# Vector-engine reordering around the layer-norm waits, and extra dummy matmuls between the tensor engine's attention steps

A Trainium2 kernel in raw Bass, reviewed for correctness before it was run.

## The reference

~~~python
import numpy as np
import jax
import jax.numpy as jnp
def _softmax(x, axis=-1):
    return jax.nn.softmax(x, axis=axis)
def _gelu(x):
    return jax.nn.gelu(x, approximate=True)
def _silu(x):
    return jax.nn.silu(x)
def _sigmoid(x):
    return jax.nn.sigmoid(x)
def _layernorm(x, axis=-1, eps=1e-05):
    m = jnp.mean(x, axis=axis, keepdims=True)
    v = jnp.var(x, axis=axis, keepdims=True)
    return (x - m) / jnp.sqrt(v + eps)
def _scatter_add(tgt, idx, src, axis=0):
    return tgt.at[idx].add(src)
def _segment_sum(src, seg, n):
    return jax.ops.segment_sum(src, seg, n)
kernel_name = 'mk_vit_tower_d1_tok_img1024_r4_a7ff59'
def setup_inputs(seed: int=0):
    np.random.seed(seed)
    _w = jnp.asarray
    def _rec_inputs():
        import jax
        import jax.numpy as jnp
        _rk = jax.random.key(seed)
        x = -0.000222058 + 0.999998 * jax.random.normal(jax.random.fold_in(_rk, 1), (64, 3, 64, 64), jnp.float32)
        return x
    x = _rec_inputs()
    def _L0_tok_setup():
        import jax, jax.numpy as jnp
        import numpy as np
        P = 16
        C = 3
        D = 256
        def _patchify(x, p):
            B, Cc, H, W = x.shape
            gh, gw = (H // p, W // p)
            x = x.reshape(B, Cc, gh, p, gw, p)
            x = x.transpose(0, 2, 4, 1, 3, 5)
            return x.reshape(B, gh * gw, Cc * p * p)
        key = jax.random.key(seed)
        k1, k2, k3, k4, k5 = jax.random.split(key, 5)
        patch_dim = C * P * P
        s1 = 1.0 / np.sqrt(patch_dim)
        s2 = 1.0 / np.sqrt(D)
        return {'x': jax.random.normal(k1, (32, C, 128, 128), dtype=jnp.float32), 'W1': jax.random.uniform(k2, (patch_dim, D), jnp.float32, -s1, s1), 'b1': jax.random.uniform(k3, (D,), jnp.float32, -s1, s1), 'W2': jax.random.uniform(k4, (D, D), jnp.float32, -s2, s2), 'b2': jax.random.uniform(k5, (D,), jnp.float32, -s2, s2)}
    _L0_tok_all = _L0_tok_setup()
    _L0_tok_in = {k: v for k, v in _L0_tok_all.items() if k in ('W1', 'b1', 'W2', 'b2')}
    del _L0_tok_all
    def _L0_attn_setup():
        import jax, jax.numpy as jnp
        import numpy as np
        import math
        B_SZ, L, D, S = (4, 1024, 256, 64)
        def _blelloch_exclusive_scan(a, b):
            def combine(p, q):
                pa, pb = p
                qa, qb = q
                return (pa * qa, pa * qb + pb)
            _, b_inc = jax.lax.associative_scan(combine, (a, b), axis=1)
            return jnp.concatenate([jnp.zeros_like(b_inc[:, :1]), b_inc[:, :-1]], axis=1)
        key = jax.random.key(seed)
        k0, k1, k2, k3 = jax.random.split(key, 4)
        x = jax.random.normal(k0, (B_SZ, L, D), dtype=jnp.float32)
        B_w = jax.random.normal(k1, (S, D), dtype=jnp.float32) * (1.0 / math.sqrt(D))
        C_w = jax.random.normal(k2, (D, S), dtype=jnp.float32) * (1.0 / math.sqrt(S))
        gate_w = jax.random.normal(k3, (D, D), dtype=jnp.float32) * (1.0 / math.sqrt(D))
        gate_b = jnp.zeros((D,), dtype=jnp.float32)
        log_decay = jnp.full((D,), math.log(0.9), dtype=jnp.float32)
        return {'x': x, 'B_w': B_w, 'C_w': C_w, 'gate_w': gate_w, 'gate_b': gate_b, 'log_decay': log_decay}
    _L0_attn_all = _L0_attn_setup()
    _L0_attn_in = {k: v for k, v in _L0_attn_all.items() if k in ('B_w', 'C_w', 'gate_w', 'gate_b', 'log_decay')}
    del _L0_attn_all
    def _L0_ffn_setup():
        import jax, jax.numpy as jnp
        import numpy as np
        key = jax.random.key(seed)
        ks = jax.random.split(key, 6)
        B, L, D, E = (4, 512, 256, 4)
        H = 4 * D
        x = jax.random.normal(ks[0], (B, L, D), dtype=jnp.float32)
        rW1 = jax.random.normal(ks[1], (D, 2 * D), dtype=jnp.float32) * (2.0 / D) ** 0.5
        rb1 = jnp.zeros((2 * D,), dtype=jnp.float32)
        rW2 = jax.random.normal(ks[2], (2 * D, E), dtype=jnp.float32) * (2.0 / (2 * D)) ** 0.5
        rb2 = jnp.zeros((E,), dtype=jnp.float32)
        We1 = jax.random.normal(ks[3], (E, D, H), dtype=jnp.float32) * (2.0 / D) ** 0.5
        be1 = jnp.zeros((E, H), dtype=jnp.float32)
        We2 = jax.random.normal(ks[4], (E, H, D), dtype=jnp.float32) * (2.0 / H) ** 0.5
        be2 = jnp.zeros((E, D), dtype=jnp.float32)
        return {'x': x, 'rW1': rW1, 'rb1': rb1, 'rW2': rW2, 'rb2': rb2, 'We1': We1, 'be1': be1, 'We2': We2, 'be2': be2}
    _L0_ffn_all = _L0_ffn_setup()
    _L0_ffn_in = {k: v for k, v in _L0_ffn_all.items() if k in ('rW1', 'rb1', 'rW2', 'rb2', 'We1', 'be1', 'We2', 'be2')}
    del _L0_ffn_all
    return {'x': x, 'L0_tok_W1': _L0_tok_in['W1'], 'L0_tok_b1': _L0_tok_in['b1'], 'L0_tok_W2': _L0_tok_in['W2'], 'L0_tok_b2': _L0_tok_in['b2'], 'L0_attn_B_w': _L0_attn_in['B_w'], 'L0_attn_C_w': _L0_attn_in['C_w'], 'L0_attn_gate_w': _L0_attn_in['gate_w'], 'L0_attn_gate_b': _L0_attn_in['gate_b'], 'L0_attn_log_decay': _L0_attn_in['log_decay'], 'L0_ffn_rW1': _L0_ffn_in['rW1'], 'L0_ffn_rb1': _L0_ffn_in['rb1'], 'L0_ffn_rW2': _L0_ffn_in['rW2'], 'L0_ffn_rb2': _L0_ffn_in['rb2'], 'L0_ffn_We1': _L0_ffn_in['We1'], 'L0_ffn_be1': _L0_ffn_in['be1'], 'L0_ffn_We2': _L0_ffn_in['We2'], 'L0_ffn_be2': _L0_ffn_in['be2']}
def reference(x, L0_tok_W1, L0_tok_b1, L0_tok_W2, L0_tok_b2, L0_attn_B_w, L0_attn_C_w, L0_attn_gate_w, L0_attn_gate_b, L0_attn_log_decay, L0_ffn_rW1, L0_ffn_rb1, L0_ffn_rW2, L0_ffn_rb2, L0_ffn_We1, L0_ffn_be1, L0_ffn_We2, L0_ffn_be2):
    import jax
    import jax.numpy as jnp
    def _L0_tok_ref(x, W1, b1, W2, b2):
        import jax, jax.numpy as jnp
        import numpy as np
        P = 16
        C = 3
        D = 256
        def _patchify(x, p):
            B, Cc, H, W = x.shape
            gh, gw = (H // p, W // p)
            x = x.reshape(B, Cc, gh, p, gw, p)
            x = x.transpose(0, 2, 4, 1, 3, 5)
            return x.reshape(B, gh * gw, Cc * p * p)
        patches = _patchify(x, P)
        h = jax.nn.silu(jnp.einsum('blk,kd->bld', patches, W1) + b1)
        return jnp.einsum('bld,de->ble', h, W2) + b2
    def _L0_attn_ref(x, B_w, C_w, gate_w, gate_b, log_decay):
        import jax, jax.numpy as jnp
        import numpy as np
        import math
        B_SZ, L, D, S = (4, 1024, 256, 64)
        def _blelloch_exclusive_scan(a, b):
            def combine(p, q):
                pa, pb = p
                qa, qb = q
                return (pa * qa, pa * qb + pb)
            _, b_inc = jax.lax.associative_scan(combine, (a, b), axis=1)
            return jnp.concatenate([jnp.zeros_like(b_inc[:, :1]), b_inc[:, :-1]], axis=1)
        Bu = jnp.einsum('bld,sd->bls', x, B_w)
        Bu_proj = jnp.einsum('bls,ds->bld', Bu, C_w)
        decay = jax.nn.sigmoid(log_decay)
        a = jnp.broadcast_to(decay, Bu_proj.shape)
        h = _blelloch_exclusive_scan(a, Bu_proj)
        gate = jax.nn.sigmoid(jnp.einsum('bld,ed->ble', x, gate_w) + gate_b)
        return gate * h
    def _L0_ffn_ref(x, rW1, rb1, rW2, rb2, We1, be1, We2, be2):
        import jax, jax.numpy as jnp
        import numpy as np
        E = We1.shape[0]
        top_k = min(2, E)
        rh = jax.nn.gelu(x @ rW1 + rb1, approximate=False)
        router_logits = rh @ rW2 + rb2
        router_probs = jax.nn.softmax(router_logits, axis=-1)
        expert_weights, expert_indices = jax.lax.top_k(router_probs, top_k)
        one_hot = jax.nn.one_hot(expert_indices, E, dtype=x.dtype)
        token_mask = one_hot.sum(axis=2)
        combine_w = (one_hot * expert_weights[..., None]).sum(axis=2)
        out = jnp.zeros_like(x)
        for e in range(E):
            xi = x * token_mask[..., e:e + 1]
            h = jax.nn.gelu(xi @ We1[e] + be1[e], approximate=False)
            yo = h @ We2[e] + be2[e]
            out = out + yo * combine_w[..., e:e + 1]
        return out
    h = _L0_tok_ref(x, L0_tok_W1, L0_tok_b1, L0_tok_W2, L0_tok_b2)
    h = h + _L0_attn_ref(_layernorm(h, axis=-1), L0_attn_B_w, L0_attn_C_w, L0_attn_gate_w, L0_attn_gate_b, L0_attn_log_decay)
    h = h + _L0_ffn_ref(_layernorm(h, axis=-1), L0_ffn_rW1, L0_ffn_rb1, L0_ffn_rW2, L0_ffn_rb2, L0_ffn_We1, L0_ffn_be1, L0_ffn_We2, L0_ffn_be2)
    return h
_drawn_inputs = setup_inputs
def setup_inputs(seed=0):
    import zlib
    import numpy as np
    out = dict(_drawn_inputs(seed))
    spreads = {'L0_attn_gate_b': (0.0, 0.1),
     'L0_attn_log_decay': (-0.10536051541566849, 0.2),
     'L0_ffn_rb1': (0.0, 0.1),
     'L0_ffn_rb2': (0.0, 0.1),
     'L0_ffn_be1': (0.0, 0.1),
     'L0_ffn_be2': (0.0, 0.1)}
    factors = {}
    for name, (base, spread) in spreads.items():
        noise = np.random.default_rng([zlib.crc32(name.encode()), seed]).standard_normal(out[name].shape)
        drawn = base * np.exp(spread * noise) if base else spread * noise
        out[name] = jnp.asarray(drawn.astype(out[name].dtype))
    for name, factor in factors.items():
        out[name] = (out[name] * factor).astype(out[name].dtype)
    return out
~~~

## The kernel before

This version passed the check below.

Parts that the change does not touch are left out, as marked.

~~~python
import concourse.bass as bass
from concourse import mybir
TOKENS, D, KP, S, R, E, HID = 1024, 256, 768, 64, 512, 4, 1024
SEQ = 16
P = 128
G = TOKENS // P
HT = TOKENS // 2
DC, KC, RC, HC = D // P, KP // P, R // P, HID // P
TOPK = 2
NT = (TOPK * TOKENS + E * (P - 1)) // P
NTP = NT + 1
EPS = 1e-5
C_IDENT, C_IOTA, C_TRI, C_ONES = 0, 128, 256, 384
C_THR19 = 512
C_IOTA20 = C_THR19 + NT
C_THR8 = C_IOTA20 + NTP
C_TOK1 = C_THR8 + G
C_PAD = C_TOK1 + G
C_ORDER = C_PAD + 1
C_RESET = C_ORDER + E * 2 * E
C_NEGHALF = C_RESET + E * G
C_COLS = C_NEGHALF + G
V_B1, V_GB, V_LD, V_RB1, V_RW2 = 0, DC, 2 * DC, 3 * DC, 3 * DC + RC
V_COLS = V_RW2 + RC * E
def tower(nc, xT, w1, w2, b2, bw, cw, gw, rw1, rb2, we1, be1, we2, be2, vecs, consts, out):
    f32, f32r, i32 = mybir.dt.float32, mybir.dt.float32r, mybir.dt.int32
    ALU = mybir.AluOpType
    ACT = mybir.ActivationFunctionType
    AX = mybir.AxisListType
    BASE = 16512
    KB = 1024
# ... lines 32 to 46 left out
    bu_lo = place("bu_lo", [TOKENS], 76, f32r)
    scan_out = place("scan_out", [DC, TOKENS], 80)
    gate = place("gate", [DC, TOKENS], 88)
    carry = place("carry", [HT], 142)
    powers = place("powers", [DC, SEQ], 207.25)
    rh_hi = place("rh_hi", [4, HT], 128, f32r)
    rh_raw = place("rh_raw", [4, HT], 136)
# ... lines 54 to 95 left out
    CH = 168.75
# ... lines 97 to 106 left out
    RT = 152.75
# ... lines 108 to 137 left out
    xn_rows = nc.dram_tensor("xn_rows", [TOKENS, D], f32, kind="Internal").ap()
    bank = [nc.alloc_psum_tensor(f"bank{i}", [P, 512], f32) for i in range(8)]
    def sem(name):
        return nc.alloc_semaphore(name)
# ... lines 142 to 168 left out
    ident = cst[:, C_IDENT:C_IDENT + P]
    def half(k):
        return slice(k * HT, (k + 1) * HT)
    def rows(g):
# ... lines 173 to 175 left out
    RB = (4, 5, 1)
    FULL = range(4, 18)
    with nc.Block() as block:
        @block.sync
        def _(sp):
            for k in range(KC):
                sp.dma_start(x_raw[:, k, half(0)], xT[k, :, half(0)]).then_inc(x_in[k], 16)
                sp.dma_start(w1_raw[:, k, :], w1[k * P:(k + 1) * P, :]).then_inc(x_in[k], 16)
            sp.dma_start(w2_raw[:, :, :], w2.rearrange("(c p) n -> p c n", p=P)).then_inc(w2_in, 16)
            for k in range(KC):
                sp.dma_start(x_raw[:, k, half(1)], xT[k, :, half(1)]).then_inc(x_in[KC + k], 16)
            sp.dma_start(b2_bc[:, :], b2.partition_broadcast(P)).then_inc(cst_in, 16)
            sp.dma_start(cst[:, :], consts[:, :]).then_inc(cst_in, 16)
# ... lines 189 to 202 left out
            for k in range(2):
                gs = slice(4 * k, 4 * k + 4)
                sp.wait_ge(h2_ok, 2 * (k + 1))
                sp.dma_start(out[half(k), :].rearrange("(g p) n -> p g n", p=P), h[:, gs, :]).then_inc(h2_stored, 16)
                sp.wait_ge(xn_v_ok, 4 + 2 * (k + 1))
                sp.wait_ge(xn_a_ok, 4 + 2 * (k + 1))
                sp.dma_start(xn_rows[half(k), :].rearrange("(g p) n -> p g n", p=P), xn[:, gs, :]).then_inc(xn_stored, 16)
            sp.wait_ge(rh_used, 2 * RC)
            sp.dma_start(be1_bc[:, :, :], be1.partition_broadcast(P)).then_inc(be_in, 16)
# ... lines 212 to 272 left out
        def _(act):
# ... lines 274 to 278 left out
            def x_high(hf, k):
                n = hf * KC + k
                act.wait_ge(x_in[n], 32 if hf == 0 else 16)
                if hf == 0:
                    nc.scalar.activation(w1_hi[:, k, :], w1_raw[:, k, :], ACT.Copy)
                hi_part(x_hi[:, k, half(hf)], x_raw[:, k, half(hf)], x_hi_ok)
            def silu(k, oc):
                act.wait_ge(embed_done, k * DC + oc + 1)
                b = bank[k * DC + oc]
                nc.scalar.activation(h1_raw[:, oc, half(k)], b[:, :], ACT.Silu, bias=vec[:, V_B1 + oc:V_B1 + oc + 1])
                nc.scalar.activation(h1_hi[:, oc, half(k)], b[:, :], ACT.Silu,
                                     bias=vec[:, V_B1 + oc:V_B1 + oc + 1]).then_inc(silu_done, 1)
            def w1e_high(e, c):
                act.wait_ge(w1e_in[e], 16)
                hi_part(w1e_hi[:, e, c], w1e_raw[:, e, c], w1e_hi_ok)
            def w2e_high(e, part):
                s = slice(4 * part, 4 * part + 4)
                act.wait_ge(w2e_in[e], 16)
                hi_part(w2e_hi[:, e, s], w2e_raw[:, e, s], w2e_hi_ok)
            def normalise(n):
                act.wait_ge(shift_ok, n + 1)
                for g in range(4 * (n % 2) + 2, 4 * (n % 2) + 4):
                    nc.scalar.activation(xn[:, g, :], h[:, g, :], ACT.Identity, bias=shift[:, g:g + 1],
                                         scale=rstd[:, g:g + 1]).then_inc(xn_a_ok, 1)
            def xT_high(n):
                for c in range(DC):
                    act.wait_ge(xnT_done, n * DC + c + 1)
                    hi_part(xT_hi[:, c, half(n % 2)], bank[(n % 2) * DC + c][:, :], xT_hi_ok)
            def bu_high(k):
                act.wait_ge(bu_done, k + 1)
                hi_part(bu_hi[:, half(k)], bank[2 * k][:, :], bu_hi_ok)
            def gates(k, oc):
                act.wait_ge(gate_done, k * DC + oc + 1)
                nc.scalar.activation(gate[:, oc, half(k)], bank[4 + 2 * k + oc][:, :], ACT.Sigmoid,
                                     bias=vec[:, V_GB + oc:V_GB + oc + 1]).then_inc(gate_ok, 1)
            def router(n):
# ... lines 315 to 345 left out
            silu(1, 1)
            normalise(0)
            xT_high(0)
            table(ACT.Sigmoid)
# ... lines 350 to 354 left out
            w1e_high(1, 0)
            normalise(1)
            xT_high(1)
            w1e_high(1, 1)
# ... lines 359 to 364 left out
            w1e_high(3, 0)
            normalise(2)
            w1e_high(3, 1)
            xT_high(2)
# ... lines 369 to 371 left out
            router(1)
            normalise(3)
            router(2)
            xT_high(3)
# ... lines 376 to 378 left out
            act.wait_ge(rh_used, RC)
            nc.scalar.activation(logitsT[0:2 * E, half(0)], bank[0][0:2 * E, :], ACT.Copy).then_inc(logitsT_ok, 1)
            router(6)
            router(7)
            act.wait_ge(rh_used, 2 * RC)
            nc.scalar.activation(logitsT[0:2 * E, half(1)], bank[2][0:2 * E, :], ACT.Copy).then_inc(logitsT_ok, 1)
            act.wait_ge(shifted_ok, 2)
            nc.scalar.activation(ex[:, :, :], lg[:, :, :], ACT.Exp).then_inc(exp_ok, 1)
# ... lines 387 to 402 left out
            def weigh(j, par, first):
# ... lines 404 to 406 left out
                nc.scalar.activation(y_w[:, par, :], y[:, par, :], ACT.Copy,
                                     scale=slot_w[:, bass.ds(j, 1)]).then_inc(yw_ok, 1)
            def step(i, par, lo=True):
                if lo or i + 1 < NT:
                    xg_high(i + 1, 1 - par)
# ... lines 412 to 415 left out
            xg_high(2, 0)
            gelu(0, 0, True)
            xg_high(3, 1)
            gelu(1, 1, True)
            weigh(0, 0, True)
            xg_high(4, 0)
            gelu(2, 0, False)
            weigh(1, 1, True)
            with act.Fori(FULL.start, FULL.stop, 2) as i:
                step(i, 0)
                step(i + 1, 1)
            for i in range(FULL.stop, NT + 2):
                if i - 1 < NT:
                    gelu(i - 1, (i - 1) % 2, False)
                weigh(i - 2, i % 2, False)
        @block.vector
        def _(dve):
            steps = [0]
            V = nc.vector
            def then(ins):
                steps[0] += 1
                ins.then_inc(dve_step, 1)
                dve.wait_ge(dve_step, steps[0])
            def lo_part(dst, src, hi, done):
                V.tensor_tensor(dst, src, bf(hi), ALU.subtract).then_inc(done, 1)
            V.memset(zero[:, :], 0.0).then_inc(zero_ok, 1)
            then(V.memset(carry[:, :], 1.0))
            V.memset(carry[:, :].rearrange("p (b t) -> p b t", t=SEQ)[:, :, 0:1], 0.0)
            V.memset(bf(rw2_st[:, :, :]), 0.0).then_inc(rw2_ok, 1)
            then(V.memset(powers[:, :, :], 1.0))
            def x_low(hf, k):
                dve.wait_ge(x_hi_ok, hf * KC + k + 1)
                if hf == 0:
                    V.tensor_tensor(w1_lo[:, k, :], w1_raw[:, k, :], bf(w1_hi[:, k, :]), ALU.subtract)
                lo_part(x_lo[:, k, half(hf)], x_raw[:, k, half(hf)], x_hi[:, k, half(hf)], x_ok)
            def h1_low(k):
                for oc in range(DC):
                    dve.wait_ge(silu_done, k * DC + oc + 1)
                    lo_part(h1_lo[:, oc, half(k)], h1_raw[:, oc, half(k)], h1_hi[:, oc, half(k)], h1_ok)
            def normalise(n, meanwhile=None):
                k = n % 2
                gs = range(4 * k, 4 * k + 4)
                for g in gs:
                    last = V.bn_stats(stats[:, g, :], h[:, g, :])
                then(last)
                for g in gs:
                    last = V.bn_aggr(mv[:, g, :], stats[:, g, :])
                then(last)
                V.tensor_scalar(veps[:, 4 * k:4 * k + 4], mv[:, 4 * k:4 * k + 4, 1], EPS, None,
                                ALU.add).then_inc(veps_ok, 1)
                if meanwhile:
                    meanwhile()
                dve.wait_ge(rstd_ok, n + 1)
                V.scalar_tensor_tensor(shift[:, 4 * k:4 * k + 4], mv[:, 4 * k:4 * k + 4, 0], -1.0,
                                       rstd[:, 4 * k:4 * k + 4], ALU.mult, ALU.mult).then_inc(shift_ok, 1)
                for g in gs[0:2]:
                    V.tensor_scalar(xn[:, g, :], h[:, g, :], mv[:, g, 0:1], rstd[:, g:g + 1], ALU.subtract,
                                    ALU.mult).then_inc(xn_v_ok, 1)
            def xT_low(n):
                k = n % 2
                for c in range(DC):
                    dve.wait_ge(xT_hi_ok, n * DC + c + 1)
                    lo_part(xT_lo[:, c, half(k)], bank[k * DC + c][:, :], xT_hi[:, c, half(k)], xT_ok)
            def embedded(k):
                for g in range(4 * k, 4 * k + 4):
                    dve.wait_ge(tok_done, g + 1)
                    V.tensor_tensor(h[:, g, :], bank[4 + g % 4][:, 0:D], b2_bc[:, :], ALU.add).then_inc(h_ok, 1)
                dve.wait_ge(h_ok, 4 * (k + 1))
            def bu_low(k):
                dve.wait_ge(bu_hi_ok, k + 1)
                lo_part(bu_lo[:, half(k)], bank[2 * k][:, :], bu_hi[:, half(k)], bu_ok)
            def attend(k, oc):
                n = k * DC + oc
                dve.wait_ge(c_done, n + 1)
                gv = gate[:, oc, half(k)].rearrange("p (b t) -> p b t", t=SEQ)
                sv = scan_out[:, oc, half(k)].rearrange("p (b t) -> p b t", t=SEQ)
                then(V.tensor_tensor(sv, bank[2 * k + 1 - oc][:, :].rearrange("p (b t) -> p b t", t=SEQ),
                                     powers[:, oc, :].unsqueeze(1).broadcast_to([P, HT // SEQ, SEQ]), ALU.mult))
                then(V.tensor_tensor_scan(scan_out[:, oc, half(k)], carry[:, :], scan_out[:, oc, half(k)], 0.0,
                                          ALU.mult, ALU.add))
                dve.wait_ge(gate_ok, n + 1)
                V.tensor_tensor(gv[:, :, 1:SEQ], gv[:, :, 1:SEQ], sv[:, :, 0:SEQ - 1], ALU.mult)
                V.memset(gv[:, :, 0:1], 0.0).then_inc(attn_ok, 1)
            def residual(k):
                for b in range(2 * k, 2 * k + 2):
                    dve.wait_ge(attnT_done, b + 1)
                    pair = h[:, 2 * b:2 * b + 2, :].rearrange("p g n -> p (g n)")
                    V.tensor_tensor(pair, bank[4 + b][:, :], pair, ALU.add).then_inc(h2_ok, 1)
                dve.wait_ge(h2_ok, 2 * (k + 1))
            def rh_low(n):
                dve.wait_ge(rh_hi_ok, n + 1)
                lo_part(rh_lo[:, n % 4, :], rh_raw[:, n % 4, :], rh_hi[:, n % 4, :], rh_ok)
            for k in range(KC):
                x_low(0, k)
            dve.wait_ge(decay_ok, 1)
            for c in range(DC):
                V.tensor_tensor_scan(powers[:, c, 1:SEQ], decay[:, c:c + 1].broadcast_to([P, SEQ - 1]),
                                     carry[:, 1:2].broadcast_to([P, SEQ - 1]), 1.0, ALU.mult, ALU.mult)
            x_low(1, 0)
            dve.wait_ge(wsm_hi_ok, 1)
            lo_part(w2_lo[:, :, :], w2_raw[:, :, :], w2_hi[:, :, :], wsm_ok)
            x_low(1, 1)
            x_low(1, 2)
            x_low(1, 3)
            h1_low(0)
            x_low(1, 4)
            x_low(1, 5)
            dve.wait_ge(cst_in, 32)
            embedded(0)
            normalise(0)
            dve.wait_ge(wsm_hi_ok, 5)
            lo_part(rw2_st[:, :, E:2 * E], vec[:, V_RW2:V_RW2 + RC * E].rearrange("p (c e) -> p c e", e=E),
                    rw2_st[:, :, 0:E], wsm_ok)
            lo_part(bw_st[:, :, S:2 * S], bw_raw[:, :, :], bw_st[:, :, 0:S], wsm_ok)
            lo_part(gw_lo[:, :, :], gw_raw[:, :, :], gw_hi[:, :, :], wsm_ok)
            lo_part(cw_lo[:, :], cw_raw[:, :], cw_hi[:, :], wsm_ok)
            h1_low(1)
            xT_low(0)
            embedded(1)
            bu_low(0)
            normalise(1)
            attend(0, 0)
            xT_low(1)
            attend(0, 1)
            bu_low(1)
            residual(0)
            normalise(2)
            attend(1, 0)
            attend(1, 1)
            xT_low(2)
            residual(1)
            normalise(3, lambda: rh_low(0))
            rh_low(1)
            rh_low(2)
            xT_low(3)
            for n in range(3, 2 * RC):
                rh_low(n)
            def mark(ins):
                steps[0] += 1
                ins.then_inc(dve_step, 1)
                return steps[0]
            def up(ap, n):
                return ap.unsqueeze(2).broadcast_to([P, ap.shape[1], n])
            def lead(ap, n):
                return ap.unsqueeze(1).broadcast_to([P, n, ap.shape[1]])
            def ge(ap):
                return ap.rearrange("p e g -> p g e")
            flat = lambda t: t[:, :, :].rearrange("p e g -> p (e g)")
            def choose(k):
                s = slice(4 * k, 4 * k + 4)
                n = 4
                dve.wait_ge(logits_done, k + 1)
                parts = bank[6 + k][:, 0:G * 2 * E].rearrange("p (g e) -> p g e", e=2 * E)[:, s]
                then(V.tensor_tensor(lg[:, s, :], parts[:, :, 0:E], lead(rb2_bc[:, :], n), ALU.add))
                then(V.tensor_tensor(lg[:, s, :], parts[:, :, E:2 * E], lg[:, s, :], ALU.add))
                pj = lg[:, s, :].unsqueeze(2).broadcast_to([P, n, E, E])
                pe_ = lg[:, s, :].unsqueeze(3).broadcast_to([P, n, E, E])
                V.tensor_tensor(beats[:, s, :, 0, :], pj, pe_, ALU.is_gt)
                compared = mark(V.tensor_tensor(beats[:, s, :, 1, :], pj, pe_, ALU.is_ge))
                topped = mark(V.tensor_reduce(lmax[:, s], lg[:, s, :], AX.X, ALU.max))
                dve.wait_ge(dve_step, compared)
                b4 = beats[:, s, :, :, :].rearrange("p g e k j -> p g (e k j)")
                masked = mark(V.tensor_tensor(b4, b4, lead(cst[:, C_ORDER:C_ORDER + 2 * E * E], n), ALU.mult))
                dve.wait_ge(dve_step, topped)
                V.tensor_tensor(lg[:, s, :], lg[:, s, :], up(lmax[:, s], E), ALU.subtract).then_inc(shifted_ok, 1)
                dve.wait_ge(dve_step, masked)
                then(V.tensor_reduce(rank[:, s, :], beats[:, s, :, :, :].rearrange("p g e k j -> p g e (k j)"), AX.X,
                                     ALU.add))
                then(V.tensor_scalar(ge(mask[:, :, s]), rank[:, s, :], TOPK - 0.5, None, ALU.is_lt))
            choose(0)
            choose(1)
            V.tensor_tensor_scan(flat(incl), cst[:, C_RESET:C_RESET + E * G], flat(mask), 0.0, ALU.mult,
                                 ALU.add).then_inc(mask_ok, 1)
            dve.wait_ge(exp_ok, 1)
            then(V.tensor_reduce(lsum[:, :], ex[:, :, :], AX.X, ALU.add))
            then(V.reciprocal(lrec[:, :], lsum[:, :]))
            V.tensor_tensor(pr[:, :, :], ex[:, :, :], up(lrec[:, :], E), ALU.mult)
            V.memset(tstart[:, 0:1], 0.0)
            dve.wait_ge(counts_done, 1)
            then(V.tensor_tensor(full[:, :, :], up(bank[3][:, E:2 * E], G), lead(cst[:, C_THR8:C_THR8 + G], E),
                                 ALU.is_gt))
            then(V.tensor_reduce(ntile[:, :], full[:, :, :], AX.X, ALU.add))
            then(V.tensor_tensor_scan(tstart[:, 1:E], cst[:, C_ONES:C_ONES + E - 1], ntile[:, 0:E - 1], 0.0, ALU.mult,
                                      ALU.add))
            then(V.scalar_tensor_tensor(base[:, :], tstart[:, :], float(P), bank[3][:, 0:E], ALU.mult, ALU.add))
            then(V.tensor_tensor(incl[:, :, :], incl[:, :, :], up(base[:, :], G), ALU.add))
            then(V.tensor_tensor(selpos[:, :, :], incl[:, :, :], mask[:, :, :], ALU.mult))
            top_slot = mark(V.tensor_reduce(pos2[:, 1, :], ge(selpos[:, :, :]), AX.X, ALU.max))
            summed = mark(V.tensor_reduce(psum2[:, :], ge(selpos[:, :, :]), AX.X, ALU.add))
            dve.wait_ge(dve_step, top_slot)
            is_top = mark(V.tensor_tensor(isb[:, :, :], selpos[:, :, :], lead(pos2[:, 1, :], E), ALU.is_equal))
            dve.wait_ge(dve_step, summed)
            pair = mark(V.tensor_tensor(pos2[:, 0, :], psum2[:, :], pos2[:, 1, :], ALU.subtract))
            dve.wait_ge(dve_step, is_top)
            others = mark(V.tensor_tensor(isa[:, :, :], mask[:, :, :], isb[:, :, :], ALU.subtract))
            dve.wait_ge(dve_step, pair)
            w2f = w2s[:, :, :].rearrange("p a g -> p (a g)")
# ... lines 613 to 645 left out
                                 lead(tstart[:, 1:E], NTP), ALU.is_ge))
            then(V.tensor_reduce(e_f[:, :], reach[:, :, :], AX.X, ALU.add))
            V.tensor_copy(e_of_tile[:, :], e_f[:, :]).then_inc(emap_ok, 1)
            dve.wait_ge(table_done, 1)
            then(V.tensor_copy(tab[:, :, :], bank[0][:, 0:3 * NTP].rearrange("p (k j) -> p k j", k=3)))
            V.tensor_scalar(gather_idx[:, :], tab[:, 0, :], -1.0, 0.0, ALU.add, ALU.max).then_inc(idx_ok, 1)
            V.tensor_tensor(slot_w[:, :], tab[:, 1, :], tab[:, 2, :], ALU.add)
            then(V.tensor_scalar(padz[:, :], tab[:, 0, :], 0.0, cst[:, C_PAD:C_PAD + 1], ALU.is_equal, ALU.mult))
            V.scalar_tensor_tensor(scatter_idx[:, :], tab[:, 0, :], -1.0, padz[:, :], ALU.add,
                                   ALU.add).then_inc(idx_ok, 1)
            for part in range(2):
                s = slice(4 * part, 4 * part + 4)
                dve.wait_ge(w2e_hi_ok, 2 * (E - 1) + part + 1)
                V.tensor_tensor(w2e_lo[:, E - 1, s], w2e_raw[:, E - 1, s], bf(w2e_hi[:, E - 1, s]),
                                ALU.subtract).then_inc(w2e_last_ok, 1)
            dve.wait_ge(be_in, 32)
            dve.wait_ge(emap_ok, 1)
            def evacuate(i, par, first):
                e = dve.value_load(e_of_tile[0:1, bass.ds(i, 1)], min_val=0, max_val=E - 1)
                for n in range(2):
                    dve.wait_ge(up_done, 2 * i + n + 1)
                    if not first:
                        dve.wait_ge(hT_done, 2 * i - 3 + n)
                    V.tensor_tensor(hpre[:, par, n * 512:(n + 1) * 512], bank[4 + n][:, :],
                                    be1_bc[:, bass.ds(e, 1), n * 512:(n + 1) * 512].squeeze(1), ALU.add).then_inc(hpre_ok, 1)
            def xg_low(j, par):
                dve.wait_ge(xg_hi_ok, j + 1)
                lo_part(xg_lo[:, par], bank[3][:, 0:D].rearrange("p (c t) -> p c t", c=DC), xg_hi[:, par], xg_ok)
            def split(j, par):
                for n in range(2):
                    dve.wait_ge(gelu_ok, 2 * j + n + 1)
                    s = slice(4 * n, 4 * n + 4)
                    lo_part(hT_lo[:, par, s], hT_raw[:, par, s], hT_hi[:, par, s], hT_ok)
            def result(j, par, first):
                e = dve.value_load(e_of_tile[0:1, bass.ds(j, 1)], min_val=0, max_val=E - 1)
                dve.wait_ge(down_done, j + 1)
                if not first:
                    dve.wait_ge(yw_ok, j - 1)
                V.tensor_tensor(y[:, par, :], bank[par][:, 0:D],
                                be2_bc[:, bass.ds(e, 1), :].squeeze(1), ALU.add).then_inc(y_ok, 1)
            def step(i, par):
                evacuate(i, par, False)
                xg_low(i + 1, 1 - par)
                split(i - 1, 1 - par)
                result(i - 2, par, False)
            xg_low(0, 0)
            for i in range(4):
                evacuate(i, i % 2, i < 2)
                xg_low(i + 1, (i + 1) % 2)
                if i >= 1:
                    split(i - 1, (i - 1) % 2)
                if i >= 2:
                    result(i - 2, i % 2, i - 2 < 2)
            with dve.Fori(FULL.start, FULL.stop, 2) as i:
                step(i, 0)
                step(i + 1, 1)
            for i in range(FULL.stop, NT + 2):
                if i < NT:
                    evacuate(i, i % 2, False)
                if i - 1 < NT:
                    split(i - 1, (i - 1) % 2)
                result(i - 2, i % 2, False)
        @block.tensor
        def _(pe):
            T = nc.tensor
            def three(dst, st_hi, st_lo, mv_hi, mv_lo, first, last):
                T.matmul(dst, st_hi, mv_hi, start=first, stop=False)
                T.matmul(dst, st_hi, mv_lo, start=False, stop=False)
                return T.matmul(dst, st_lo, mv_hi, start=False, stop=last)
            def keep_warm(count):
                z = zero[:, :].bitcast(mybir.dt.bfloat16)
                for _ in range(count):
                    T.matmul(bank[7][:, :], z[:, 0:P], z, start=True, stop=True)
            def embed(hf, k):
                x = slice(hf * HT, (hf + 1) * HT)
                pe.wait_ge(x_hi_ok, hf * KC + k + 1)
                for oc in range(DC):
                    T.matmul(bank[hf * DC + oc][:, :], w1_hi[:, k, oc * P:(oc + 1) * P], x_hi[:, k, x], start=k == 0,
                             stop=False)
                pe.wait_ge(x_ok, hf * KC + k + 1)
                for oc in range(DC):
                    o = slice(oc * P, (oc + 1) * P)
                    T.matmul(bank[hf * DC + oc][:, :], w1_hi[:, k, o], x_lo[:, k, x], start=False, stop=False)
                    ins = T.matmul(bank[hf * DC + oc][:, :], w1_lo[:, k, o], x_hi[:, k, x], start=False,
                                   stop=k == KC - 1)
                    if k == KC - 1:
                        ins.then_inc(embed_done, 1)
            def second_layer(k):
                for g in range(4 * k, 4 * k + 4):
                    pe.wait_ge(h1_ok, DC * (k + 1))
                    if g >= 4:
                        pe.wait_ge(h_ok, g - 3)
                    for c in range(DC):
                        ins = three(bank[4 + g % 4][:, 0:D], h1_hi[:, c, rows(g)], h1_lo[:, c, rows(g)],
                                    w2_hi[:, c, :], w2_lo[:, c, :], c == 0, c == DC - 1)
                    ins.then_inc(tok_done, 1)
            def transpose_xn(n):
                k = n % 2
                for c in range(DC):
                    for g in range(4 * k, 4 * k + 4):
                        if g % 4 < 2:
                            pe.wait_ge(xn_v_ok, 2 * n + g % 4 + 1)
                        else:
                            pe.wait_ge(xn_a_ok, 2 * n + g % 4 - 1)
                        ins = T.transpose(bank[k * DC + c][:, rows(g % 4)], xn[:, g, c * P:(c + 1) * P], ident)
                    ins.then_inc(xnT_done, 1)
            def b_proj(k):
                pe.wait_ge(xT_ok, DC * (k + 1))
                dst = bank[2 * k][:, :]
                for c in range(DC):
                    T.matmul(dst, bw_st[:, c, :], xT_hi[:, c, half(k)], start=c == 0, stop=False)
                    ins = T.matmul(dst, bw_st[:, c, :], xT_lo[:, c, half(k)], start=False, stop=c == DC - 1)
                ins.then_inc(bu_done, 1)
            def gate_proj(k, oc):
                o = slice(oc * P, (oc + 1) * P)
                pe.wait_ge(h_ok, 5 + 2 * k + oc)
                for c in range(DC):
                    ins = three(bank[4 + 2 * k + oc][:, :], gw_hi[:, c, o], gw_lo[:, c, o],
                                xT_hi[:, c, half(k)], xT_lo[:, c, half(k)], c == 0, c == DC - 1)
                ins.then_inc(gate_done, 1)
            def c_proj(k):
                pe.wait_ge(bu_ok, k + 1)
                for oc in range(DC):
                    o = slice(oc * P, (oc + 1) * P)
                    three(bank[2 * k + 1 - oc][:, :], cw_hi[:, o], cw_lo[:, o], bu_hi[:, half(k)], bu_lo[:, half(k)],
                          True, True).then_inc(c_done, 1)
            def turn_back(k):
                pe.wait_ge(attn_ok, DC * (k + 1))
                for g in range(4 * k, 4 * k + 4):
                    for c in range(DC):
                        ins = T.transpose(bank[4 + g // 2][:, (g % 2) * D + c * P:(g % 2) * D + (c + 1) * P],
                                          gate[:, c, rows(g)], ident)
                    if g % 2 == 1:
                        ins.then_inc(attnT_done, 1)
            def logits(n):
                k, rc = divmod(n, RC)
                pe.wait_ge(rh_ok, n + 1)
                T.matmul(bank[2 * k][:, :], rw2_st[:, rc, :], rh_hi[:, n % 4, :], start=rc == 0, stop=False)
                T.matmul(bank[2 * k][:, :], rw2_st[:, rc, :], rh_lo[:, n % 4, :], start=False,
                         stop=rc == RC - 1).then_inc(rh_used, 1)
            def router(n):
                k, rc = divmod(n, RC)
                pe.wait_ge(xT_ok, 2 * DC + DC * (k + 1))
                if n >= 3:
                    pe.wait_ge(rh_hi_ok, n - 2)
                o = slice(rc * P, (rc + 1) * P)
                for c in range(DC):
                    ins = three(bank[RB[n % 3]][:, :], rw1_hi[:, c, o], rw1_lo[:, c, o],
                                xT_hi[:, c, half(k)], xT_lo[:, c, half(k)], c == 0, c == DC - 1)
                ins.then_inc(router_done, 1)
            def turn_logits(k):
                pe.wait_ge(logitsT_ok, k + 1)
                pe.wait_ge(h2_ok, G // 2)
                for g in range(4 * k, 4 * k + 4):
                    ins = T.transpose(bank[6 + k][:, g * 2 * E:(g + 1) * 2 * E], logitsT[0:2 * E, rows(g)],
                                      cst[0:2 * E, C_IDENT:C_IDENT + 2 * E])
                ins.then_inc(logits_done, 1)
            pe.wait_ge(zero_ok, 1)
            keep_warm(10)
            for k in range(KC):
                embed(0, k)
            for k in range(3):
                embed(1, k)
            pe.wait_ge(wsm_ok, 1)
            second_layer(0)
            for k in range(3, KC):
                embed(1, k)
            pe.wait_ge(cst_in, 32)
            transpose_xn(0)
            second_layer(1)
            pe.wait_ge(wsm_ok, 5)
            b_proj(0)
            gate_proj(0, 0)
            gate_proj(0, 1)
            c_proj(0)
            transpose_xn(1)
            b_proj(1)
            gate_proj(1, 0)
            turn_back(0)
            gate_proj(1, 1)
            c_proj(1)
            transpose_xn(2)
            turn_back(1)
            pe.wait_ge(rw1_ok, 1)
            router(0)
            router(1)
            router(2)
            logits(0)
            router(3)
            logits(1)
            transpose_xn(3)
            logits(2)
            router(4)
            logits(3)
            router(5)
            logits(4)
            router(6)
            turn_logits(0)
            logits(5)
            router(7)
            logits(6)
            logits(7)
            turn_logits(1)
            pe.wait_ge(mask_ok, 1)
            T.matmul(bank[3][:, 0:E], cst[:, C_TRI:C_TRI + P], incl[:, :, G - 1], start=True, stop=True)
            T.matmul(bank[3][:, E:2 * E], cst[:, C_ONES:C_ONES + P], incl[:, :, G - 1], start=True,
                     stop=True).then_inc(counts_done, 1)
            keep_warm(24)
            for a in range(2 * G):
                pe.wait_ge(onehot_ok, 2 * a // G + 1)
                ins = T.matmul(bank[0][:, 0:3 * NTP], oh_lo[:, a, :],
                               tab_rhs[:, a].rearrange("p k j -> p (k j)"), start=a == 0, stop=a == 2 * G - 1)
            ins.then_inc(table_done, 1)
            keep_warm(10)
            def turn_in(j, par, count):
                pe.wait_ge(gathered[par], 16 * count)
                if not isinstance(j, int) or j >= 1:
                    pe.wait_ge(xg_ok, j)
                for c in range(DC):
                    ins = T.transpose(bank[3][:, c * P:(c + 1) * P], xg[:, par, c * P:(c + 1) * P], ident)
                ins.then_inc(xgT_done, 1)
            def up_proj(i, par, first):
                e = pe.value_load(e_of_tile[0:1, bass.ds(i, 1)], min_val=0, max_val=E - 1)
                pe.wait_ge(xg_ok, i + 1)
                for n in range(2):
                    if not first:
                        pe.wait_ge(hpre_ok, 2 * i - 1 + n)
                    hs = slice(n * 512, (n + 1) * 512)
                    for c in range(DC):
                        w_hi = w1e_hi[:, bass.ds(e, 1), c, hs].squeeze(1)
                        w_lo = w1e_lo[:, bass.ds(e, 1), c, hs].squeeze(1)
                        ins = three(bank[4 + n][:, :], xg_hi[:, par, c, :], xg_lo[:, par, c, :], w_hi, w_lo,
                                    c == 0, c == DC - 1)
                    ins.then_inc(up_done, 1)
            def turn(j, par, first):
                for n in range(2):
                    pe.wait_ge(hpre_ok, 2 * j + n + 1)
                    if not first:
                        pe.wait_ge(gelu_ok, 2 * j - 1 + n)
                    for c in range(4):
                        hc = 4 * n + c
                        ins = T.transpose(bank[6 + n][:, rows(c)], hpre[:, par, hc * P:(hc + 1) * P], ident)
                    ins.then_inc(hT_done, 1)
            def down_proj(j, par, first):
                e = pe.value_load(e_of_tile[0:1, bass.ds(j, 1)], min_val=0, max_val=E - 1)
                if not first:
                    pe.wait_ge(y_ok, j - 1)
                for hc in range(HC):
                    if hc % 4 == 0:
                        pe.wait_ge(hT_ok, 2 * j + hc // 4 + 1)
                    w_hi = w2e_hi[:, bass.ds(e, 1), hc, :].squeeze(1)
                    w_lo = w2e_lo[:, bass.ds(e, 1), hc, :].squeeze(1)
                    ins = three(bank[par][:, 0:D], hT_hi[:, par, hc, :], hT_lo[:, par, hc, :], w_hi, w_lo,
# ... lines 899 to 926 left out
def kernel(**inputs):
# ... lines 928 to 953 left out
    aps = {k: nc.dram_tensor(f"in_{k}", v.shape, mb.dt.from_np(v.dtype), kind="ExternalInput").ap()
           for k, v in arrays.items()}
    out = nc.dram_tensor("out_rows", (TOKENS + P, D), mb.dt.float32, kind="ExternalOutput").ap()
    tower(nc, *(aps[k] for k in arrays), out)
    r = run_bass_kernel_spmd(nc, [{f"in_{k}": v for k, v in arrays.items()}], core_ids=[0])
    return r.results[0]["out_rows"][:TOKENS].reshape(64, SEQ, D)
~~~

## The change

The change fills two stalls on the vector engine. While it waits for the reciprocal standard deviation, it now computes the low part of B·u for the first half (inside `normalise(1)`) and the decayed prefix sum of one attention chunk (inside `normalise(2)`). For the second of these, `attend` is split into `attend_sum` and `attend_gate`. On the tensor engine, short bursts of zero matmuls go into PSUM banks that are idle at that point, so that the array's clock stays up across the attention phase.

~~~diff
--- before.py
+++ after.py
@@ -483,20 +483,26 @@
                 dve.wait_ge(h_ok, 4 * (k + 1))
             def bu_low(k):
                 dve.wait_ge(bu_hi_ok, k + 1)
                 lo_part(bu_lo[:, half(k)], bank[2 * k][:, :], bu_hi[:, half(k)], bu_ok)
-            def attend(k, oc):
+            def attend_sum(k, oc):
                 n = k * DC + oc
                 dve.wait_ge(c_done, n + 1)
-                gv = gate[:, oc, half(k)].rearrange("p (b t) -> p b t", t=SEQ)
                 sv = scan_out[:, oc, half(k)].rearrange("p (b t) -> p b t", t=SEQ)
                 then(V.tensor_tensor(sv, bank[2 * k + 1 - oc][:, :].rearrange("p (b t) -> p b t", t=SEQ),
                                      powers[:, oc, :].unsqueeze(1).broadcast_to([P, HT // SEQ, SEQ]), ALU.mult))
                 then(V.tensor_tensor_scan(scan_out[:, oc, half(k)], carry[:, :], scan_out[:, oc, half(k)], 0.0,
                                           ALU.mult, ALU.add))
+            def attend_gate(k, oc):
+                n = k * DC + oc
+                gv = gate[:, oc, half(k)].rearrange("p (b t) -> p b t", t=SEQ)
+                sv = scan_out[:, oc, half(k)].rearrange("p (b t) -> p b t", t=SEQ)
                 dve.wait_ge(gate_ok, n + 1)
                 V.tensor_tensor(gv[:, :, 1:SEQ], gv[:, :, 1:SEQ], sv[:, :, 0:SEQ - 1], ALU.mult)
                 V.memset(gv[:, :, 0:1], 0.0).then_inc(attn_ok, 1)
+            def attend(k, oc):
+                attend_sum(k, oc)
+                attend_gate(k, oc)
             def residual(k):
                 for b in range(2 * k, 2 * k + 2):
                     dve.wait_ge(attnT_done, b + 1)
                     pair = h[:, 2 * b:2 * b + 2, :].rearrange("p g n -> p (g n)")
@@ -531,17 +537,16 @@
             lo_part(cw_lo[:, :], cw_raw[:, :], cw_hi[:, :], wsm_ok)
             h1_low(1)
             xT_low(0)
             embedded(1)
-            bu_low(0)
-            normalise(1)
+            normalise(1, lambda: bu_low(0))
             attend(0, 0)
             xT_low(1)
             attend(0, 1)
             bu_low(1)
             residual(0)
-            normalise(2)
-            attend(1, 0)
+            normalise(2, lambda: attend_sum(1, 0))
+            attend_gate(1, 0)
             attend(1, 1)
             xT_low(2)
             residual(1)
             normalise(3, lambda: rh_low(0))
@@ -711,12 +716,12 @@
             def three(dst, st_hi, st_lo, mv_hi, mv_lo, first, last):
                 T.matmul(dst, st_hi, mv_hi, start=first, stop=False)
                 T.matmul(dst, st_hi, mv_lo, start=False, stop=False)
                 return T.matmul(dst, st_lo, mv_hi, start=False, stop=last)
-            def keep_warm(count):
+            def keep_warm(count, b=7):
                 z = zero[:, :].bitcast(mybir.dt.bfloat16)
                 for _ in range(count):
-                    T.matmul(bank[7][:, :], z[:, 0:P], z, start=True, stop=True)
+                    T.matmul(bank[b][:, :], z[:, 0:P], z, start=True, stop=True)
             def embed(hf, k):
                 x = slice(hf * HT, (hf + 1) * HT)
                 pe.wait_ge(x_hi_ok, hf * KC + k + 1)
                 for oc in range(DC):
@@ -817,16 +822,20 @@
             b_proj(0)
             gate_proj(0, 0)
             gate_proj(0, 1)
             c_proj(0)
+            keep_warm(3, 6)
             transpose_xn(1)
+            keep_warm(3, 6)
             b_proj(1)
             gate_proj(1, 0)
             turn_back(0)
             gate_proj(1, 1)
             c_proj(1)
+            keep_warm(4, 0)
             transpose_xn(2)
             turn_back(1)
+            keep_warm(4, 4)
             pe.wait_ge(rw1_ok, 1)
             router(0)
             router(1)
             router(2)
~~~

## The check

The check is the build for the chip, then a run in the instruction-level simulator with its race detector on. The run must end, and the outputs must be finite and agree with the reference within bounds. The ways it can end:

A. it passes
B. a data race: two accesses to the same memory (SBUF, PSUM or DRAM) that nothing orders, a PSUM bank conflict among them
C. a semaphore race: a wait that different increments can meet, or an increment or clear that is not ordered with a wait and can change what the wait sees
D. deadlock or hang: instructions wait on each other for ever, whether the build finds the cycle, the simulator stops, or the run times out
E. NaN or inf turns up in an output or on the way
F. wrong values: finite, but they differ from the reference by more than the check allows
G. a read of memory that was never written or still holds another tile's data, or an access out of bounds
H. the build refuses the kernel: no space, an operand or instruction that the hardware rules do not allow, or a check of the builder such as low-precision accumulation
I. the chip stops the program with an error

## The review, before the run

The riskiest edit is the dummy matmuls. Each overwrites a whole PSUM bank, and `keep_warm` has no wait of its own. Each burst therefore depends on waits that the tensor engine has already passed.

**`keep_warm(3, 6)` after `c_proj(0)`.** Bank 6 last held `second_layer(1)`, g=6, which `embedded(1)` reads (h_ok 7). The gate projections before the burst wait only for h_ok 5 and 6, so they do not cover this read. `c_proj(0)` does, with `pe.wait_ge(bu_ok, k + 1)`. bu_ok 1 comes from `bu_low(0)`, now inside `normalise(1)`. That is still after `embedded(1)`, which ends in `dve.wait_ge(h_ok, 4 * (k + 1))`, that is 8. Bank 6 is drained. `gates(0, *)` reads banks 4 and 5 only.

**Second `keep_warm(3, 6)`.** Nothing else touches bank 6 until `gate_proj(1, 0)`, a later matmul on the same engine that opens with start=True.

**`keep_warm(4, 0)` after `c_proj(1)`.** Bank 0 held `c_proj(0)`, oc=1 (`2*k+1-oc` = 0). `attend(0, 1)` reads it under `then(...)`. The vector engine then runs `bu_low(1)`, giving bu_ok 2, and `c_proj(1)` waits for 2. The scalar engine's earlier read in `bu_high(0)` is ordered through bu_hi_ok and bu_ok 1. `transpose_xn(2)` follows on the same engine.

**`keep_warm(4, 4)` before `router(0)`.** This runs ahead of the router's own xT_ok wait. Bank 4 held `turn_back(0)`, read by `residual(0)`, which ends with a wait for h2_ok 2. `transpose_xn(2)` waits for xn_v_ok 5 and `turn_back(1)` for attn_ok 4, and both are posted after `residual(0)`. `residual(1)` reads banks 6 and 7, so it does not conflict.

**Accumulation state.** Every dummy matmul is start=True, stop=True, and no group is open in its bank. The PSUM page of the Trainium skill says a starting matmul clears the written bits of its whole bank. No live partial sum sits in banks 6, 6, 0 or 4 at these points.

**Deadlock, `normalise(1)`.** `veps_ok` is posted before the callback. `bu_low(0)` waits for bu_hi_ok 1. In the old order it already preceded shift_ok 2, so `bu_high(0)` must precede the scalar engine's `normalise(1)`. No cycle is added.

**Deadlock, `normalise(2)`.** shift_ok 3 and xn_v_ok 5 now depend on c_done 3. The tensor engine reaches `c_proj(1)` before `transpose_xn(2)`. After `transpose_xn(1)` and up to there it needs xT_ok 4, h_ok 8, attn_ok 2 and bu_ok 2. All are posted by `xT_low(1)`, `embedded(1)`, `attend(0, 1)` and `bu_low(1)`, which precede `normalise(2)`. gate_ok 3 is waited on only in `attend_gate(1, 0)`, after shift_ok 3, as before.

**Split of `attend`.** n=2 gives c_done 3 in the sum and gate_ok 3 in the gate. The scan is inside `then`, so `attend_gate` reads finished `scan_out`. attn_ok still gets one increment per chunk, four in all. dve_step values follow program order.

**SBUF reuse.** `carry` (142–144 KB) overlaps `rh_raw[:, 3]` (142–144 KB). The router waits for xT_ok 6, posted by `xT_low(2)` after `attend(1, 1)`, so the last carry read is ordered first. `scan_out[:, 0, half(1)]` is written earlier than before; the same 4 KB row's first half was already overwritten by `attend(0, 0)`. `bu_lo` is written later, but its only reader waits on bu_ok. The layer-norm scratch for groups 4–7 is disjoint from groups 0–3 by index.

**Banks in the moved work.** `bu_low(0)` reads bank 0 before `c_proj(0)` may overwrite it. `attend_sum(1, 0)` reads bank 3 while the tensor engine writes bank 2 and then bank 0. `transpose_xn(3)` needs xn_v_ok 7, which is later.

**Numerics, shapes, build.** The arithmetic is the same. The dummy matmul has the existing form with only the bank index changed.

**Least trusted place.** The placement of `zero` is not shown, and it is now read mid-kernel. The unchanged `keep_warm(24)` and `keep_warm(10)` still read it later, and no second memset is visible, which suggests it stays live throughout.

Chances: A 93%, B 3%, C 0.5%, D 1%, E 0.5%, F 1%, G 0.5%, H 0.3%, I 0.2%.

Forecast: A

## The result

The version passed the check.

## An earlier try

An earlier version of this change failed with a data race:

~~~text
PsumBankConflict: PSUM bank conflict (core 0): Activation READ(bank7) and the earlier PE WRITE(bank7) both use PSUM bank 7, partitions 0-31, and nothing orders them: the earlier instruction is PE instruction #208 and engine Activation is only synchronized with PE instructions through #198. Two engines may not access one 2048-byte PSUM bank within the same 32-partition quadrant at the same time, reads included and whether or not their bytes overlap (here partitions 0-127 on PE and 0-127 on Activation): the bank is one single-ported RAM per partition and the hardware does not arbitrate. On trn2 the NEFF runs to completion and NRT reports TRAINIUM_NC_ERROR_TYPE_PSUM_COLLISION (NRT_EXEC_COMPLETED_WITH_ERR, code 1004), a colliding read can return corrupted data and a colliding Activation or DVE write is mostly dropped; measured for every pairing of a PE write, an Activation read or write and a DVE read or write in one block, clean across quadrants and across banks. Order the two with a semaphore wait, or put them on different banks. (neuron-cc's scheduler fences such pairs, in a pass concourse does not run; Tile serializes the accesses to each PSUM bank.)
[cut]
~~~

From that version to this one:

~~~diff
--- before.py
+++ after.py
@@ -711,22 +711,22 @@
                     split(i - 1, (i - 1) % 2)
                 result(i - 2, i % 2, False)
         @block.tensor
         def _(pe):
             T = nc.tensor
             def three(dst, st_hi, st_lo, mv_hi, mv_lo, first, last):
                 T.matmul(dst, st_hi, mv_hi, start=first, stop=False)
                 T.matmul(dst, st_hi, mv_lo, start=False, stop=False)
                 return T.matmul(dst, st_lo, mv_hi, start=False, stop=last)
-            def keep_warm(count):
+            def keep_warm(count, b=7):
                 z = zero[:, :].bitcast(mybir.dt.bfloat16)
                 for _ in range(count):
-                    T.matmul(bank[7][:, :], z[:, 0:P], z, start=True, stop=True)
+                    T.matmul(bank[b][:, :], z[:, 0:P], z, start=True, stop=True)
             def embed(hf, k):
                 x = slice(hf * HT, (hf + 1) * HT)
                 pe.wait_ge(x_hi_ok, hf * KC + k + 1)
                 for oc in range(DC):
                     T.matmul(bank[hf * DC + oc][:, :], w1_hi[:, k, oc * P:(oc + 1) * P], x_hi[:, k, x], start=k == 0,
                              stop=False)
                 pe.wait_ge(x_ok, hf * KC + k + 1)
                 for oc in range(DC):
                     o = slice(oc * P, (oc + 1) * P)
@@ -817,30 +817,30 @@
                 embed(1, k)
             pe.wait_ge(cst_in, 32)
             transpose_xn(0)
             second_layer(1)
             pe.wait_ge(wsm_ok, 5)
             b_proj(0)
             gate_proj(0, 0)
             gate_proj(0, 1)
             c_proj(0)
-            keep_warm(3)
+            keep_warm(3, 6)
             transpose_xn(1)
-            keep_warm(3)
+            keep_warm(3, 6)
             b_proj(1)
             gate_proj(1, 0)
             turn_back(0)
             gate_proj(1, 1)
             c_proj(1)
-            keep_warm(4)
+            keep_warm(4, 0)
             transpose_xn(2)
             turn_back(1)
-            keep_warm(4)
+            keep_warm(4, 4)
             pe.wait_ge(rw1_ok, 1)
             router(0)
             router(1)
             router(2)
             logits(0)
             router(3)
             logits(1)
             transpose_xn(3)
             logits(2)
~~~

## Why

The outcome turns on which bank each dummy burst overwrites. `keep_warm` has no wait of its own, so each burst is ordered only by waits the tensor engine has already passed.

The earlier try shows where that was too little. All four bursts then wrote bank 7. Counting tensor-engine matmuls and transposes from 1, `second_layer(1)` ends at 138, and `b_proj(0)`, two gate projections and `c_proj(0)` reach 160. The first burst, `transpose_xn(1)` and the second burst reach 174. `b_proj(1)`, `gate_proj(1, 0)`, `turn_back(0)` and `gate_proj(1, 1)` reach 178, 184, 192 and 198, `c_proj(1)` reaches 204, and the third burst is 205 to 208.

The report's #198 and #208 therefore fit the last matmul of `gate_proj(1, 1)` and the last dummy matmul after `c_proj(1)`. The Activation read is `gates(1, 1)`, on `bank[4 + 2 * k + oc]`, which is bank 7. It starts after gate_done 4. No wait before the third burst depends on that read ending: `c_proj(1)` adds only `pe.wait_ge(bu_ok, k + 1)`.

**Third burst, now bank 0.** That bank last held `c_proj(0)`, oc 1. `attend(0, 1)` reads it inside `then(...)`, and only afterwards does `bu_low(1)` post bu_ok 2. The scalar engine's `bu_high(0)` read comes before bu_ok 1 through bu_hi_ok. For bank 6 the printed lines show no edge from the `gates(1, 0)` read either; whether `bu_high(1)` and so bu_ok 2 comes after it lies in scalar-engine lines left out. Bank 4 would have failed by the code, because `residual(0)` comes after `bu_low(1)` (not run).

**Fourth burst, now bank 4.** `residual(0)` reads bank 4 and comes before `normalise(2)`. The tensor engine has waited for xn_v_ok 5 in `transpose_xn(2)`. The scalar read by `gates(0, 0)` is covered by gate_ok 1 in `attend`, then by attn_ok 2 in `turn_back(0)`. On bank 7 this burst would have overwritten the `turn_back(1)` results that `residual(1)` still has to read. The printed report does not show that second fault (not run alone).

**First two bursts, now bank 6.** `embedded(1)` drains the bank before `bu_low(0)` posts bu_ok 1, and `c_proj(0)` waits for it. The slip to avoid is calling `bu_low(0)` ahead of `embedded(1)`, which would remove that cover (not run). By the same argument these two bursts were safe on bank 7. No printed run tests them separately.

**Values.** The bursts use `start=True, stop=True` and add no partial sum to a live group. The next use of each bank is a later transpose or a matmul with start=True on the same engine.

**Vector-engine moves.** `normalise(2)` now waits for c_done 3 before it posts xn_v_ok 5. In tensor-engine order `c_proj(1)` stands before `transpose_xn(2)`, so c_done 3 does not depend on the tensor engine's wait for xn_v_ok 5. With those two calls swapped, the tensor engine would stop at `transpose_xn(2)` waiting for xn_v_ok 5. The vector engine would stop in `attend_sum(1, 0)` waiting for c_done 3 from the `c_proj(1)` behind it, a deadlock (not run). `bu_low(0)` already preceded shift_ok 2 in the old order, so its move adds no wait.

The pass settles races and values as the simulator checks them. It does not settle whether the change saves time. The scalar engine's order for `gates` and the reciprocal deviation lies in lines left out, as do many buffer addresses.

## On a chip

The Trainium skill's PSUM page measures collisions on one bank and 32-partition quadrant mostly as wrong data with an error status, and the orderings that prevent them here rest on the code's semaphore lines. Whether the bursts keep the array clock up and shorten the run is open: nothing shown measures it.

## The review in hindsight

The review was right. The deciding step was its premise that "`keep_warm` has no wait of its own", followed by a check of each burst's bank against its last reader and the wait that covers it. For the burst that had failed earlier, it found the `attend(0, 1)` read under `then(...)`, followed by bu_ok 2, and also the scalar engine's `bu_high(0)` read. The `c_proj(1)` before `transpose_xn(2)` order correctly closed the deadlock question.

There is one small gap. In its bank 4 paragraph it named only the vector readers and gave no covering wait for the scalar reader, `gates(0, 0)`, which it had placed on that bank under the first burst. That read is covered through gate_ok 1 and attn_ok 2, so the conclusion stands, but a scalar read of exactly this kind broke the earlier try on bank 7. It also did not work out which other banks would have been unsafe at these points.

## What to carry to other kernels

When filler matmuls go into a PSUM bank, list every other engine's access to that bank up to that point, including reads still to come of the data it now holds, and look for a wait already passed by the tensor engine that implies each has ended. A wait on one reader's semaphore covers another reader only if that other read is itself ordered before the increment. Repeat this for each insertion point: the bank that is idle at one point can be in use a few calls later. When work moves ahead of an increment that another engine waits for, check that the work's producer stands, in the producer's own engine order, before any wait that now depends on that work.
